# A change to a kernel

A Trainium2 kernel in Tile for eight cores. Each change is traced through the code before it is run; then its result is given, and at the end why.

## The reference

~~~python
import numpy as np
import jax
import jax.numpy as jnp
def _softmax(x, axis=-1):
    return jax.nn.softmax(x, axis=axis)
def _gelu(x):
    return jax.nn.gelu(x, approximate=True)
def _silu(x):
    return jax.nn.silu(x)
def _sigmoid(x):
    return jax.nn.sigmoid(x)
def _layernorm(x, axis=-1, eps=1e-5):
    m = jnp.mean(x, axis=axis, keepdims=True)
    v = jnp.var(x, axis=axis, keepdims=True)
    return (x - m) / jnp.sqrt(v + eps)
def _scatter_add(tgt, idx, src, axis=0):
    return tgt.at[idx].add(src)
def _segment_sum(src, seg, n):
    return jax.ops.segment_sum(src, seg, n)
kernel_name = 'mk_conv_preact_d1_conv_nchw128_9bf02f'
def setup_float32(seed: int = 0):
    np.random.seed(seed)
    _w = jnp.asarray
    def _rec_inputs():
        import jax
        import jax.numpy as jnp
        _gk = jax.random.key(0)
        x = -0.000296 + 1 * jax.random.normal(jax.random.fold_in(_gk, 1), (160, 128, 32, 32), jnp.float32)
        return x
    x = _rec_inputs()
    def _L0_conv_setup():
        import jax, jax.numpy as jnp
        import numpy as np
        N = 5
        IN_CH = 128
        OUT_CH = 128
        K = 3
        STRIDE = 1
        PAD = 1
        RES_DENOS = (3.0, 5.0)
        def _ste_floor(v):
            return v + jax.lax.stop_gradient(jnp.floor(v) - v)
        key = jax.random.key(0)
        kx, ku = jax.random.split(key)
        D = IN_CH * OUT_CH * K * K
        x = jax.random.normal(kx, (160, IN_CH, 32, 32), dtype=jnp.float32)
        U = jax.random.normal(ku, (N, D), dtype=jnp.float32) * jnp.sqrt(2.0 / D).astype(jnp.float32)
        return {'x': x, 'U': U}
    _L0_conv_all = _L0_conv_setup()
    _L0_conv_in = {k: v for k, v in _L0_conv_all.items() if k in ('U', )}
    del _L0_conv_all
    return {
        "x": x,
        "L0_conv_U": _L0_conv_in["U"],
    }
def reference_float32(x, L0_conv_U):
    import jax
    import jax.numpy as jnp
    def _L0_conv_ref(x, U):
        import jax, jax.numpy as jnp
        import numpy as np
        N = 5
        IN_CH = 128
        OUT_CH = 128
        K = 3
        STRIDE = 1
        PAD = 1
        RES_DENOS = (3.0, 5.0)
        def _ste_floor(v):
            return v + jax.lax.stop_gradient(jnp.floor(v) - v)
        beta = jnp.max(U)
        alpha = jnp.min(U)
        s1 = (beta - alpha) / RES_DENOS[0]
        v1 = s1 * _ste_floor(U / s1)
        s2 = s1 / RES_DENOS[1]
        v2 = s2 * _ste_floor((U - v1) / s2)
        w = (v1 + v2).reshape(OUT_CH * N, IN_CH, K, K)
        B, C, H, W = x.shape
        xb = x.reshape(B // N, N * C, H, W)
        act = jax.lax.conv_general_dilated(xb, w, window_strides=(STRIDE, STRIDE), padding=[(PAD, PAD), (PAD, PAD)], dimension_numbers=('NCHW', 'OIHW', 'NCHW'), feature_group_count=N)
        b2, c2, h2, w2 = act.shape
        return act.reshape(b2 * N, c2 // N, h2, w2)
    def _gn(v, G=32, eps=1e-5):
        B_, C_, H_, W_ = v.shape
        g = v.reshape(B_, G, C_ // G, H_, W_)
        m = jnp.mean(g, axis=(2, 3, 4), keepdims=True)
        s = jnp.var(g, axis=(2, 3, 4), keepdims=True)
        return ((g - m) / jnp.sqrt(s + eps)).reshape(v.shape)
    def _ln_c(v, eps=1e-6):
        m = jnp.mean(v, axis=1, keepdims=True)
        s = jnp.var(v, axis=1, keepdims=True)
        return (v - m) / jnp.sqrt(s + eps)
    def _ln_t(v, eps=1e-5):
        m = jnp.mean(v, axis=-1, keepdims=True)
        s = jnp.var(v, axis=-1, keepdims=True)
        return (v - m) / jnp.sqrt(s + eps)
    def _to_tokens(v):
        B_, C_, H_, W_ = v.shape
        return v.reshape(B_, C_, H_ * W_).transpose(0, 2, 1)
    def _from_tokens(t, like):
        B_, C_, H_, W_ = like.shape
        return t.transpose(0, 2, 1).reshape(B_, C_, H_, W_)
    x = x + _L0_conv_ref(_gn(x), L0_conv_U)
    return x
def setup_inputs():
    return {k: jnp.asarray(v).astype(jnp.bfloat16) for k, v in setup_float32(0).items()}
def reference(**inputs):
    out = reference_float32(**{k: v.astype(jnp.float32) for k, v in inputs.items()})
    return jax.tree.map(lambda v: v.astype(jnp.bfloat16), out)
~~~

## The kernel

This version passes the check below.

~~~python
import concourse.bass as bass
import concourse.tile as tile
from concourse import mybir
from concourse.libnrt import get_dma_mask_from_physical, logical_to_physical_core_id, PhysicalAddress
from concourse.masks import make_identity
BF = mybir.dt.bfloat16
F32 = mybir.dt.float32
ET = mybir.EngineType
ALU = mybir.AluOpType
ACTF = mybir.ActivationFunctionType
AX = mybir.AxisListType
N_ARMS = 256
COUNTS = (4, 4, 4, 5, 5)
SLOTS = 4
MAGIC = 1.5 * 2.0**23
N_WARM = 24
def input_shard_spec():
    return {}
POS = [(s, p) for s in range(5) for p in range(COUNTS[s])]
FIRST = [sum(COUNTS[:s]) for s in range(5)]
N_POS = len(POS)
MSGS = [[0], [0], [1]] + [[j, j + 1] for j in range(2, N_POS, 2)]
def image_of(rank, j):
    s, p = POS[j]
    shared = 7 * COUNTS[s]
    q = shared + p if rank == 0 else 7 * p + rank - 1
    if q >= 32:
        return None
    return 5 * q + s
def kernel(tc, ins, outs):
    nc = tc.nc
    x_d = ins["x"].rearrange("b c h w -> c b (h w)")
    u_d = ins["L0_conv_U"].rearrange("n (o k) -> n o k", o=128)
    out_d = outs[0].rearrange("b c h w -> c b (h w)")
    with (
        tc.sbuf_pool(name="keep", bufs=1) as keep,
        tc.sbuf_pool(name="work", bufs=3) as work,
        tc.psum_pool(name="ps_t", bufs=3) as ps_t,
        tc.psum_pool(name="ps_c", bufs=4) as ps_c,
        tc.psum_pool(name="ps_s", bufs=1) as ps_s,
        tc.manual_schedule(engines={ET.PE, ET.Activation, ET.DVE, ET.SP, ET.Pool}),
    ):
        recv = {
            (r, k): keep.tile([128, 2, 1024], BF, name=f"recv_{r}_{k}")
            for r in range(1, 8)
            for k in range(SLOTS)
        }
        xt = []
        for m, g in enumerate(MSGS):
            shape = [128, 512] if m < 2 else [128, len(g) * 1024]
            xt.append(keep.tile(shape, BF, name=f"x_{m}"))
        def half_of(j, h):
            if j == 0:
                return xt[h][:, :]
            m = 2 if j == 1 else 3 + (j - 2) // 2
            k = 0 if j == 1 else (j - 2) % 2
            return xt[m][:, 1024 * k + 512 * h : 1024 * k + 512 * h + 512]
        def whole(j):
            m = 2 if j == 1 else 3 + (j - 2) // 2
            k = 0 if j == 1 else (j - 2) % 2
            return xt[m][:, 1024 * k : 1024 * k + 1024]
        ut = [keep.tile([128, 1152], BF, name=f"u_{s}") for s in range(5)]
        wt = [keep.tile([128, 9, 128], BF, name=f"w_{s}") for s in range(5)]
        xp = [keep.tile([128, 34, 34], BF, name=f"xp_{i}") for i in range(4)]
        with tc.collective(
            replica_groups=[list(range(8))],
            shared_outs=[t[:] for t in recv.values()],
            sems=7 * SLOTS + 2,
        ) as cc:
            arrived = {(r, k): cc.sems[(r - 1) * SLOTS + k] for r, k in recv}
            ack = cc.sems[7 * SLOTS :]
            def load(j):
                for arm in tc.SwitchCoreId([ET.SP], n=N_ARMS):
                    for i in j:
                        b = image_of(arm.logical % 8, i)
                        if b is None:
                            continue
                        if i == 0:
                            for h in range(2):
                                nc.sync.dma_start(out=half_of(0, h), in_=x_d[:, b, 512 * h : 512 * h + 512])
                        else:
                            nc.sync.dma_start(out=whole(i), in_=x_d[:, b, :])
            nc.sync.dma_start(out=ut[0][:], in_=u_d[0])
            nc.scalar.dma_start(out=ut[1][:], in_=u_d[1])
            nc.scalar.dma_start(out=ut[2][:], in_=u_d[2])
            nc.scalar.dma_start(out=ut[4][:], in_=u_d[4])
            nc.sync.dma_start(out=ut[3][:], in_=u_d[3])
            warm = keep.tile([128, 512], BF, name="warm")
            nc.vector.memset(warm[:], 0.0)
            ones2 = keep.tile([2, 128], BF, name="ones2")
            nc.vector.memset(ones2[:], 1.0)
            half = keep.tile([128, 1], F32, name="half")
            nc.vector.memset(half[:], -0.5 + 2.0**-20)
            eps = keep.tile([128, 1], F32, name="eps")
            nc.vector.memset(eps[:], 1e-5)
            gmask = keep.tile([128, 128], F32, name="gmask")
            nc.vector.memset(gmask[:], 0.25)
            ident = keep.tile([128, 128], BF, name="ident")
            make_identity(nc, ident[:])
            g3 = gmask[:].rearrange("p (g k) -> p g k", k=4)
            nc.gpsimd.affine_select(
                out=g3, in_=g3, pattern=[[-4, 32], [0, 4]], compare_op=ALU.is_ge,
                fill=0.0, base=0, channel_multiplier=1,
            )
            nc.gpsimd.affine_select(
                out=g3, in_=g3, pattern=[[4, 32], [0, 4]], compare_op=ALU.is_ge,
                fill=0.0, base=3, channel_multiplier=-1,
            )
            for t in xp:
                nc.gpsimd.memset(t[:], 0.0)
            for j in range(N_POS):
                if any(image_of(r, j) is None for r in range(8)):
                    nc.gpsimd.memset(whole(j), 0.0)
            root = keep.tile([128, 1], F32, name="root")
            nc.scalar.activation(out=root[:], in_=eps[:], func=ACTF.Sqrt)
            load(range(N_POS))
            u3 = [u[:].rearrange("p (i t) -> p i t", t=9) for u in ut]
            stage = {}
            def w_turn(s, c):
                pw = ps_t.tile([128, 3, 128], F32, name="pw")
                for t in range(3):
                    nc.tensor.matmul(pw[:, t, :], lhsT=u3[s][:, :, 3 * c + t], rhs=ident[:], start=True, stop=True)
                stage[s, c] = pw
            def w_scale(s, c):
                tf = work.tile([128, 3, 128], F32, name="tf")
                pw = stage.pop((s, c))
                nc.scalar.activation(out=tf[:], in_=pw[:], func=ACTF.Identity, bias=half[:], scale=inv[:])
                stage[s, c] = tf
            def w_round(s, c):
                tf = stage.pop((s, c))
                nc.vector.tensor_scalar(
                    out=wt[s][:, 3 * c : 3 * c + 3, :], in0=tf[:], scalar1=MAGIC, scalar2=-MAGIC,
                    op0=ALU.add, op1=ALU.add,
                )
            def bn(j, mv, i):
                st = work.tile([128, 2, 6], F32, name="st")
                for h in range(2):
                    nc.vector.bn_stats(out=st[:, h, :], in_=half_of(j, h))
                nc.vector.bn_aggr(out=mv[:, i, :], in_=st[:])
            def second_moment(mv, n):
                sq = work.tile([128, n], F32, name="sq")
                nc.vector.tensor_tensor(out=sq[:], in0=mv[:, :, 0], in1=mv[:, :, 0], op=ALU.mult)
                nc.vector.tensor_tensor(out=mv[:, :, 1], in0=mv[:, :, 1], in1=sq[:], op=ALU.add)
            def spread(mvs, n):
                pg = ps_s.tile([128, n, 2], F32, name="pt")
                for i, mv in enumerate(mvs):
                    nc.tensor.matmul(pg[:], lhsT=gmask[:], rhs=mv[:], start=i == 0, stop=i == len(mvs) - 1)
                return pg
            def norm_of(pg, n):
                gm = work.tile([128, n, 2], F32, name="gm")
                nc.vector.tensor_copy(out=gm[:], in_=pg[:])
                var = work.tile([128, n], F32, name="var")
                nc.vector.tensor_tensor(out=var[:], in0=gm[:, :, 0], in1=gm[:, :, 0], op=ALU.mult)
                nc.vector.tensor_tensor(out=var[:], in0=gm[:, :, 1], in1=var[:], op=ALU.subtract)
                nc.vector.tensor_scalar(out=var[:], in0=var[:], scalar1=0.0, scalar2=None, op0=ALU.max)
                std = work.tile([128, n], F32, name="std")
                nc.scalar.activation(out=std[:], in_=var[:], func=ACTF.Sqrt, bias=eps[:])
                rstd = work.tile([128, n], F32, name="rstd")
                nc.vector.reciprocal(out=rstd[:], in_=std[:])
                nb = work.tile([128, n], F32, name="nb")
                nc.vector.scalar_tensor_tensor(
                    out=nb[:], in0=gm[:, :, 0], scalar=-1.0, in1=rstd[:], op0=ALU.mult, op1=ALU.mult
                )
                return [(rstd[:, i : i + 1], nb[:, i : i + 1]) for i in range(n)]
            def normalise(j, ab):
                pad = xp[j % len(xp)]
                if j == 0:
                    for h in range(2):
                        nc.scalar.activation(
                            out=pad[:, 1 + 16 * h : 17 + 16 * h, 1:33],
                            in_=half_of(0, h).rearrange("p (h w) -> p h w", w=32),
                            func=ACTF.Identity, bias=ab[1], scale=ab[0],
                        )
                else:
                    nc.scalar.activation(
                        out=pad[:, 1:33, 1:33], in_=whole(j).rearrange("p (h w) -> p h w", w=32),
                        func=ACTF.Identity, bias=ab[1], scale=ab[0],
                    )
            for i in range(N_WARM):
                pd = ps_c.tile([128, 512], F32, name="ps")
                nc.tensor.matmul(pd[:], lhsT=warm[:, :128], rhs=warm[:], start=True, stop=True)
            for c in range(3):
                w_turn(0, c)
            mx = keep.tile([128, 1152], BF, name="mx")
            mn = keep.tile([128, 1152], BF, name="mn")
            for s in range(1, 5):
                for dst, op in ((mx, ALU.max), (mn, ALU.min)):
                    a = ut[0] if s == 1 else dst
                    nc.vector.tensor_tensor(out=dst[:], in0=a[:], in1=ut[s][:], op=op)
            for n in (576, 288):
                for dst, op in ((mx, ALU.max), (mn, ALU.min)):
                    nc.vector.tensor_tensor(out=dst[:, :n], in0=dst[:, :n], in1=dst[:, n : 2 * n], op=op)
            mm = keep.tile([128, 2], BF, name="mm")
            nc.vector.tensor_reduce(out=mm[:, 0:1], in_=mx[:, :288], axis=AX.X, op=ALU.max)
            nc.vector.tensor_reduce(out=mm[:, 1:2], in_=mn[:, :288], axis=AX.X, op=ALU.min, negate=True)
            junk = keep.tile([128, 512], BF, name="junk")
            mv0 = []
            for h in range(2):
                mv = keep.tile([128, 1, 2], F32, name=f"mv0_{h}")
                nc.scalar.activation(
                    out=junk[:], in_=half_of(0, h), func=ACTF.Identity, scale=1.0 / 1024, accum_out=mv[:, 0, 0:1]
                )
                nc.scalar.activation(
                    out=junk[:], in_=half_of(0, h), func=ACTF.Square, scale=1.0 / 32, accum_out=mv[:, 0, 1:2]
                )
                mv0.append(mv)
            pg = spread(mv0, 1)
            pt = ps_c.tile([2, 128], F32, name="ps")
            nc.tensor.matmul(pt[:], lhsT=mm[:], rhs=ident[:], start=True, stop=True)
            norm = {0: norm_of(pg, 1)[0]}
            normalise(0, norm[0])
            rm = keep.tile([2, 1], BF, name="rm")
            nc.vector.tensor_reduce(out=rm[:], in_=pt[:], axis=AX.X, op=ALU.max)
            pr = ps_c.tile([128, 1], F32, name="ps")
            nc.tensor.matmul(pr[:], lhsT=ones2[:], rhs=rm[:], start=True, stop=True)
            s2 = keep.tile([128, 1], F32, name="s2")
            nc.vector.tensor_scalar(out=s2[:], in0=pr[:], scalar1=1.0 / 15.0, scalar2=None, op0=ALU.mult)
            inv = keep.tile([128, 1], F32, name="inv")
            nc.vector.reciprocal(out=inv[:], in_=s2[:])
            for c in range(3):
                w_scale(0, c)
                w_round(0, c)
            steps = [[] for _ in range(2 * N_POS)]
            box = {}
            def later(k, f, *a):
                steps[k].append(lambda: f(*a))
            def bn_into(key, js, i):
                if i == 0:
                    box[key] = work.tile([128, len(js), 2], F32, name="mv")
                bn(js[i], box[key], i)
                if i == len(js) - 1:
                    second_moment(box[key], len(js))
            def finish(key, js):
                pg = spread([box[key]], len(js))
                for j, ab in zip(js, norm_of(pg, len(js))):
                    norm[j] = ab
            def norm_late(j):
                normalise(j, norm[j])
            later(0, bn_into, "one", [1], 0)
            later(1, finish, "one", [1])
            later(1, norm_late, 1)
            for n in range((N_POS - 2) // 2):
                a, b = 2 * n + 2, 2 * n + 3
                k = 4 * n if n else 1
                later(k, bn_into, n, [a, b], 0)
                later(k + 1, bn_into, n, [a, b], 1)
                later(k + 2, finish, n, [a, b])
                later(k + 2, norm_late, a)
                later(4 * n + 3 if n else 4, norm_late, b)
            for s in range(1, 5):
                for c in range(3):
                    k = 2 * FIRST[s] - 6 + c
                    later(k, w_turn, s, c)
                    later(k, w_scale, s, c)
                    later(k + 1, w_round, s, c)
            for j in range(N_POS):
                s, _ = POS[j]
                pad = xp[j % len(xp)]
                for h in range(2):
                    for f in steps[2 * j + h]:
                        f()
                    ps = ps_c.tile([128, 512], F32, name="ps")
                    for t in range(9):
                        dy, dx = divmod(t, 3)
                        nc.tensor.matmul(
                            ps[:].rearrange("p (h w) -> p h w", w=32), lhsT=wt[s][:, t, :],
                            rhs=pad[:, 16 * h + dy : 16 * h + dy + 16, dx : dx + 32],
                            start=t == 0, stop=t == 8,
                        )
                    half_x = half_of(j, h)
                    nc.vector.scalar_tensor_tensor(
                        out=half_x, in0=ps[:], scalar=s2[:], in1=half_x, op0=ALU.mult, op1=ALU.add
                    )
            def store(src, bs, m):
                if m < 2:
                    nc.sync.dma_start(out=out_d[:, bs[0], 512 * m : 512 * m + 512], in_=src)
                elif len(bs) == 2 and (bs[1] - bs[0]) > 0 and m > 2:
                    step = bs[1] - bs[0]
                    nc.sync.dma_start(
                        out=out_d[:, bs[0] : bs[1] + 1 : step, :], in_=src.rearrange("p (k n) -> p k n", k=2)
                    )
                else:
                    for i, b in enumerate(bs):
                        nc.sync.dma_start(out=out_d[:, b, :], in_=src[:, 1024 * i : 1024 * i + 1024])
            def images(r, m):
                return [b for b in (image_of(r, j) for j in MSGS[m]) if b is not None]
            def span(r, m):
                if m < 2:
                    return slice(0, 512)
                have = [i for i, j in enumerate(MSGS[m]) if image_of(r, j) is not None]
                return slice(1024 * have[0], 1024 * have[-1] + 1024) if have else None
            for arm in tc.SwitchCoreId([ET.Pool, ET.SP], n=N_ARMS):
                me = arm.logical % 8
                chip = arm.logical - me
                phys = lambda rank: PhysicalAddress.from_phys(
                    logical_to_physical_core_id(chip + rank, arm.node_id_4), node_id=arm.node_id_4
                )
                if me:
                    to = phys(0)
                    mask = get_dma_mask_from_physical(arm.pa.phys, to.phys)
                    for m in range(len(MSGS)):
                        at = span(me, m)
                        if at is None:
                            continue
                        if m >= SLOTS and m % 2 == 0:
                            cc.wait_inc(ack[m // 2 % 2], 1, block_collective=True)
                        k = m % SLOTS
                        cc.remote_dma(
                            recv[me, k][:].rearrange("p k n -> p (k n)")[:, at], xt[m][:, at],
                            remote_sem=arrived[me, k], pid=to.pnc, routing_id=to.rid, dma_engine_mask=mask,
                        )
                else:
                    cc.wait_entry_barrier(synchronizes=[recv[1, 0][:]])
                    for m in range(len(MSGS)):
                        bs = images(0, m)
                        if bs:
                            for i, b in enumerate(bs):
                                store(xt[m][:, :512] if m < 2 else xt[m][:, 1024 * i : 1024 * i + 1024], [b], m)
                        for r in range(1, 8):
                            bs = images(r, m)
                            if not bs:
                                continue
                            k = m % SLOTS
                            frm = phys(r)
                            mask = get_dma_mask_from_physical(frm.phys, arm.pa.phys)
                            cc.wait_inc(arrived[r, k], mask.bit_count(), acquire=[recv[r, k][:]])
                            store(recv[r, k][:].rearrange("p k n -> p (k n)")[:, span(r, m)], bs, m)
                            if m % 2 == 1 and m + SLOTS - 1 < len(MSGS) and images(r, m + SLOTS - 1):
                                back = get_dma_mask_from_physical(arm.pa.phys, frm.phys)
                                cc.remote_sem_update(
                                    ack[m // 2 % 2], pid=frm.pnc, routing_id=frm.rid,
                                    dma_engine_mask=back & -back,
                                    release=[recv[r, k - 1][:], recv[r, k][:]],
                                )
~~~

## The check

Each version is built for the chip and then run in the instruction-level simulator with its race detector on. The run must end, and the outputs must be finite and agree with the reference within bounds. A version can fail by a data race, a semaphore race, a deadlock, NaN or inf, wrong values, a read of memory that it has not written, or a refusal by the build. The simulator fills memory that was never written with NaN and refuses most reads of bytes that still belong to an earlier tile. Tile gives a tile its slot at its first write; tiles of one tag take their slots in the order in which the code first writes them, while other ready work may be reordered; a deadlock over slots is found when the kernel is built.

## Change 1, to the kernel above

~~~diff
--- before.py
+++ after.py
@@ -45,6 +45,7 @@
             for r in range(1, 8)
             for k in range(SLOTS)
         }
+        every = keep.tile([2, 8, 1], F32, name="every")
         xt = []
         for m, g in enumerate(MSGS):
             shape = [128, 512] if m < 2 else [128, len(g) * 1024]
@@ -64,15 +65,23 @@
         xp = [keep.tile([128, 34, 34], BF, name=f"xp_{i}") for i in range(4)]
         with tc.collective(
             replica_groups=[list(range(8))],
-            shared_outs=[t[:] for t in recv.values()],
-            sems=7 * SLOTS + 2,
+            shared_outs=[t[:] for t in recv.values()] + [every[:]],
+            sems=7 * SLOTS + 3,
         ) as cc:
             arrived = {(r, k): cc.sems[(r - 1) * SLOTS + k] for r, k in recv}
-            ack = cc.sems[7 * SLOTS :]
-            def load(j):
+            ack = cc.sems[7 * SLOTS : 7 * SLOTS + 2]
+            every_sem = cc.sems[7 * SLOTS + 2]
+            u_flat = ins["L0_conv_U"].rearrange("n k -> (n k)")
+            share = 5 * 128 * 1152 // 8
+            piece = keep.tile([128, share // 128], BF, name="piece")
+            def load(js, ranged=False):
                 for arm in tc.SwitchCoreId([ET.SP], n=N_ARMS):
-                    for i in j:
-                        b = image_of(arm.logical % 8, i)
+                    r = arm.logical % 8
+                    if ranged:
+                        mine = u_flat[r * share : (r + 1) * share].rearrange("(p f) -> p f", p=128)
+                        nc.sync.dma_start(out=piece[:], in_=mine)
+                    for i in js:
+                        b = image_of(r, i)
                         if b is None:
                             continue
                         if i == 0:
@@ -80,11 +89,8 @@
                                 nc.sync.dma_start(out=half_of(0, h), in_=x_d[:, b, 512 * h : 512 * h + 512])
                         else:
                             nc.sync.dma_start(out=whole(i), in_=x_d[:, b, :])
-            nc.sync.dma_start(out=ut[0][:], in_=u_d[0])
-            nc.scalar.dma_start(out=ut[1][:], in_=u_d[1])
-            nc.scalar.dma_start(out=ut[2][:], in_=u_d[2])
-            nc.scalar.dma_start(out=ut[4][:], in_=u_d[4])
-            nc.sync.dma_start(out=ut[3][:], in_=u_d[3])
+            def load_u(s):
+                nc.sync.dma_start(out=ut[s][:], in_=u_d[s])
             warm = keep.tile([128, 512], BF, name="warm")
             nc.vector.memset(warm[:], 0.0)
             ones2 = keep.tile([2, 128], BF, name="ones2")
@@ -95,6 +101,9 @@
             nc.vector.memset(eps[:], 1e-5)
             gmask = keep.tile([128, 128], F32, name="gmask")
             nc.vector.memset(gmask[:], 0.25)
+            for t in xp:
+                nc.vector.memset(t[:, 0:34:33, :], 0.0)
+                nc.vector.memset(t[:, :, 0:34:33], 0.0)
             ident = keep.tile([128, 128], BF, name="ident")
             make_identity(nc, ident[:])
             g3 = gmask[:].rearrange("p (g k) -> p g k", k=4)
@@ -106,14 +115,21 @@
                 out=g3, in_=g3, pattern=[[4, 32], [0, 4]], compare_op=ALU.is_ge,
                 fill=0.0, base=3, channel_multiplier=-1,
             )
-            for t in xp:
-                nc.gpsimd.memset(t[:], 0.0)
-            for j in range(N_POS):
-                if any(image_of(r, j) is None for r in range(8)):
-                    nc.gpsimd.memset(whole(j), 0.0)
             root = keep.tile([128, 1], F32, name="root")
             nc.scalar.activation(out=root[:], in_=eps[:], func=ACTF.Sqrt)
-            load(range(N_POS))
+            load([0], ranged=True)
+            load_u(0)
+            load([1])
+            load_u(1)
+            load([2])
+            load([3])
+            load([4])
+            load([5])
+            load_u(2)
+            for j in range(6, 8):
+                load([j])
+            load_u(3)
+            load_u(4)
             u3 = [u[:].rearrange("p (i t) -> p i t", t=9) for u in ut]
             stage = {}
             def w_turn(s, c):
@@ -121,10 +137,15 @@
                 for t in range(3):
                     nc.tensor.matmul(pw[:, t, :], lhsT=u3[s][:, :, 3 * c + t], rhs=ident[:], start=True, stop=True)
                 stage[s, c] = pw
-            def w_scale(s, c):
+            def w_scale(s, c, on_dve=False):
                 tf = work.tile([128, 3, 128], F32, name="tf")
                 pw = stage.pop((s, c))
-                nc.scalar.activation(out=tf[:], in_=pw[:], func=ACTF.Identity, bias=half[:], scale=inv[:])
+                if on_dve:
+                    nc.vector.tensor_scalar(
+                        out=tf[:], in0=pw[:], scalar1=inv[:], scalar2=half[:], op0=ALU.mult, op1=ALU.add
+                    )
+                else:
+                    nc.scalar.activation(out=tf[:], in_=pw[:], func=ACTF.Identity, bias=half[:], scale=inv[:])
                 stage[s, c] = tf
             def w_round(s, c):
                 tf = stage.pop((s, c))
@@ -176,54 +197,59 @@
                         out=pad[:, 1:33, 1:33], in_=whole(j).rearrange("p (h w) -> p h w", w=32),
                         func=ACTF.Identity, bias=ab[1], scale=ab[0],
                     )
-            for i in range(N_WARM):
-                pd = ps_c.tile([128, 512], F32, name="ps")
-                nc.tensor.matmul(pd[:], lhsT=warm[:, :128], rhs=warm[:], start=True, stop=True)
+            def warm_up(n):
+                for _ in range(n):
+                    pd = ps_c.tile([128, 512], F32, name="ps")
+                    nc.tensor.matmul(pd[:], lhsT=warm[:, :128], rhs=warm[:], start=True, stop=True)
+            warm_up(7)
+            mm = keep.tile([128, 2], BF, name="mm")
+            for i, op in enumerate((ALU.max, ALU.min)):
+                fold = keep.tile([128, 360], BF, name=f"fold_{i}")
+                nc.vector.tensor_tensor(out=fold[:], in0=piece[:, :360], in1=piece[:, 360:], op=op)
+                nc.vector.tensor_tensor(out=fold[:, :180], in0=fold[:, :180], in1=fold[:, 180:], op=op)
+                nc.vector.tensor_reduce(out=mm[:, i : i + 1], in_=fold[:, :180], axis=AX.X, op=op, negate=i == 1)
+            pt = ps_c.tile([2, 128], F32, name="ps")
+            nc.tensor.matmul(pt[:], lhsT=mm[:], rhs=ident[:], start=True, stop=True)
+            rm = keep.tile([2, 1], F32, name="rm")
+            nc.vector.tensor_reduce(out=rm[:], in_=pt[:], axis=AX.X, op=ALU.max)
+            cc.remote_dma_broadcast_einops(every[:], rm[:], remote_sem=every_sem, repeat="R p f -> S p R f")
+            cc.wait_inc(every_sem, 16, acquire=[every[:]])
+            for j in range(N_POS):
+                if any(image_of(r, j) is None for r in range(8)):
+                    nc.gpsimd.memset(whole(j).bitcast(F32), 0.0)
+            for j in range(8, N_POS):
+                load([j])
+            mv0 = keep.tile([128, 1, 2], F32, name="mv0")
+            bn(0, mv0, 0)
+            second_moment(mv0, 1)
+            warm_up(6)
             for c in range(3):
                 w_turn(0, c)
-            mx = keep.tile([128, 1152], BF, name="mx")
-            mn = keep.tile([128, 1152], BF, name="mn")
-            for s in range(1, 5):
-                for dst, op in ((mx, ALU.max), (mn, ALU.min)):
-                    a = ut[0] if s == 1 else dst
-                    nc.vector.tensor_tensor(out=dst[:], in0=a[:], in1=ut[s][:], op=op)
-            for n in (576, 288):
-                for dst, op in ((mx, ALU.max), (mn, ALU.min)):
-                    nc.vector.tensor_tensor(out=dst[:, :n], in0=dst[:, :n], in1=dst[:, n : 2 * n], op=op)
-            mm = keep.tile([128, 2], BF, name="mm")
-            nc.vector.tensor_reduce(out=mm[:, 0:1], in_=mx[:, :288], axis=AX.X, op=ALU.max)
-            nc.vector.tensor_reduce(out=mm[:, 1:2], in_=mn[:, :288], axis=AX.X, op=ALU.min, negate=True)
-            junk = keep.tile([128, 512], BF, name="junk")
-            mv0 = []
-            for h in range(2):
-                mv = keep.tile([128, 1, 2], F32, name=f"mv0_{h}")
-                nc.scalar.activation(
-                    out=junk[:], in_=half_of(0, h), func=ACTF.Identity, scale=1.0 / 1024, accum_out=mv[:, 0, 0:1]
-                )
-                nc.scalar.activation(
-                    out=junk[:], in_=half_of(0, h), func=ACTF.Square, scale=1.0 / 32, accum_out=mv[:, 0, 1:2]
-                )
-                mv0.append(mv)
-            pg = spread(mv0, 1)
-            pt = ps_c.tile([2, 128], F32, name="ps")
-            nc.tensor.matmul(pt[:], lhsT=mm[:], rhs=ident[:], start=True, stop=True)
+            pg = spread([mv0], 1)
             norm = {0: norm_of(pg, 1)[0]}
             normalise(0, norm[0])
-            rm = keep.tile([2, 1], BF, name="rm")
-            nc.vector.tensor_reduce(out=rm[:], in_=pt[:], axis=AX.X, op=ALU.max)
+            warm_up(6)
+            top = keep.tile([2, 1], BF, name="top")
+            nc.vector.tensor_reduce(out=top[:], in_=every[:].rearrange("p r f -> p (r f)"), axis=AX.X, op=ALU.max)
             pr = ps_c.tile([128, 1], F32, name="ps")
-            nc.tensor.matmul(pr[:], lhsT=ones2[:], rhs=rm[:], start=True, stop=True)
+            nc.tensor.matmul(pr[:], lhsT=ones2[:], rhs=top[:], start=True, stop=True)
             s2 = keep.tile([128, 1], F32, name="s2")
             nc.vector.tensor_scalar(out=s2[:], in0=pr[:], scalar1=1.0 / 15.0, scalar2=None, op0=ALU.mult)
             inv = keep.tile([128, 1], F32, name="inv")
             nc.vector.reciprocal(out=inv[:], in_=s2[:])
-            for c in range(3):
-                w_scale(0, c)
-                w_round(0, c)
+            w_scale(0, 0, on_dve=True)
+            w_scale(0, 1)
+            w_round(0, 0)
+            w_scale(0, 2)
+            w_round(0, 1)
+            w_round(0, 2)
             steps = [[] for _ in range(2 * N_POS)]
+            mids = [[] for _ in range(2 * N_POS)]
             box = {}
             def later(k, f, *a):
                 steps[k].append(lambda: f(*a))
+            def later_mid(k, f, *a):
+                mids[k].append(lambda: f(*a))
             def bn_into(key, js, i):
                 if i == 0:
                     box[key] = work.tile([128, len(js), 2], F32, name="mv")
@@ -244,8 +270,8 @@
                 k = 4 * n if n else 1
                 later(k, bn_into, n, [a, b], 0)
                 later(k + 1, bn_into, n, [a, b], 1)
-                later(k + 2, finish, n, [a, b])
-                later(k + 2, norm_late, a)
+                (later_mid if n else later)(k + 2, finish, n, [a, b])
+                (later_mid if n else later)(k + 2, norm_late, a)
                 later(4 * n + 3 if n else 4, norm_late, b)
             for s in range(1, 5):
                 for c in range(3):
@@ -261,6 +287,9 @@
                         f()
                     ps = ps_c.tile([128, 512], F32, name="ps")
                     for t in range(9):
+                        if t == 5:
+                            for f in mids[2 * j + h]:
+                                f()
                         dy, dx = divmod(t, 3)
                         nc.tensor.matmul(
                             ps[:].rearrange("p (h w) -> p h w", w=32), lhsT=wt[s][:, t, :],
~~~

### Trace

1. The hunks, in order.
- New `every` [2, 8, 1] F32, added to `shared_outs`; `sems` goes from 30 to 31.
- `ack` is cut to two semaphores; `every_sem` is index 30. New `piece` [128, 720] BF.
- `load` gains `ranged`, which loads an eighth of U per core. The five U loads move to SP, between image loads.
- DVE zeroes the `xp` borders, replacing whole Pool memsets. The Pool memset of absent images moves below the broadcast and is bitcast to F32.
- `w_scale` gains a DVE form.
- Warm-up splits into 7, 6 and 6. The max/min works on `piece`; partial maxima go through `every`. Position 0 uses `bn` in place of two activations per half.
- `rm` becomes F32; `top` is new. Round and scale of weight set 0 are reordered.
- `mids` runs some `finish` and `norm_late` calls before tap 5.

2. Does the eighth cover U? `share = 5 * 128 * 1152 // 8` = 737280 / 8 = 92160, and 92160 / 128 = 720. Core 0 reads [0, 92160), core 3 [276480, 368640), core 7 [645120, 737280). The union is all of U, with no gap. `piece[:, :360]` and `piece[:, 360:]` are both 360 wide. The second fold reads [0,180) and [180,360) and writes [0,180) exactly over `in0`, then 180 elements are reduced. `mm[:, 0]` is the maximum and `mm[:, 1]` the negated minimum. All U values are bf16, so BF outputs lose nothing.

3. Transposing: `pt` [2, 128] = `mm`ᵀ · `ident`, a plain fp32 product with one non-zero term per column. `rm` [2, 1] F32 holds the core's maximum and negated minimum, on partitions 0 and 1. `ident` is written by `make_identity` earlier in the text, so `pt` has its operand.

4. Who writes `every`? Only the broadcast `cc.remote_dma_broadcast_einops(every[:], rm[:], ... "R p f -> S p R f")`. Source ranks R land in the second axis, and `every` is p, R, f = 2, 8, 1; the shapes match `rm` as p, f = 2, 1. `top` reads all eight slots and reduces to [2, 1]; it equals the global pair, again exact in bf16. `ones2` [2, 128] against `top` [2, 1] gives beta − alpha on all 128 partitions, and 1/15 of that is s2, as in the reference.

5. Can the wait on `every_sem` pass early? Eight sources must share the count of 16, which is two each if the total is 16. Then 16 is reached only by all increments, and no smaller subset satisfies it. The number each source gives is inside the collective call and is not printed; 16 is consistent with a 16-engine broadcast divided among eight peers. Only this one wait uses index 30, and `arrived` spans 0 to 27 and `ack` 28 to 29, so no other increment meets it. `acquire=[every[:]]` is what orders the DVE read of `top` behind the arrival.

6. Does any core wait before it sends? The broadcast stands before the wait in every core's program, and its inputs are `piece`, `mm`, `pt`, `rm`, all local. No cycle across cores follows. Entry to the collective: a remote write into `every` precedes the printed `wait_entry_barrier`, which only core 0 executes. The other cores already call `remote_dma` with no printed barrier, so the sending calls' own barrier is unseen. No local instruction writes `every` earlier, so an early arrival would overwrite nothing and nothing would overwrite it.

7. Memsets against loads. `image_of` is None on core 0 for set 3, where q = 35 + p, and for set 4; that is j = 12 to 21. For sets 0 to 2, core 0 has q = 28 to 31, all present. Loads issued before the memsets are j = 0 to 7; loads after are 8 to 21. So every memset tile is loaded only after its memset, in program order, and the same bytes carry the dependency. The bitcast of 1024 bf16 gives 512 F32 words of zero, at 2048-byte multiples in tile `x_m`. The memset sits in SBUF, so Pool may write it.

8. `xp` borders: `0:34:33` gives rows 0 and 33, then columns 0 and 33. `normalise` writes rows 1 to 32 and columns 1 to 32; for j = 0, halves give 1 to 16 and 17 to 32. Tap windows read rows 16h+dy to 16h+dy+15, at most 33, and columns to 33. Every byte has a writer before position j convolves. Positions 4 and later rewrite only the interior, so the borders stay zero.

9. Position 0 statistics: `bn(0, mv0, 0)` runs `bn_stats` on both 512-wide halves, aggregates to mean and variance, and `second_moment` adds the squared mean. `gmask` at 0.25 averages four channels. `norm_of` then subtracts correctly. `mv0` is a keep tile with a single use.

10. DVE `w_scale`: `pw` in PSUM is the only tensor input, with two F32 [128, 1] scalars, which satisfies the one-dtype rule of the Trainium skill's page on DVE scalar operands. It computes pw·inv + half, the same as the activation. `tf` has 3 slots: allocations 0, 1, 2 are made with rounds 0, 1, 2 following, so no slot is awaited by something behind it. `pw` takes exactly three `ps_t` banks, each released by its scale.

11. PSUM `ps` tag: 7 warm, `pt`, 6 warm, 6 warm, `pr`, then the loop, rotating over four slots. A warm-up tile has no reader, so it is released by its matmul. `pt` is released by `rm`, which depends only on PE work ahead of it. `pr` waits on `top`; PE stalls there, but the broadcast does not need later PE work. Banks remain 3 + 4 + 1 = 8.

12. Does `mids` break an accumulation? At t = 5 the spread matmul goes to `ps_s`, a different bank from the open `ps` group, so its clear by `start` cannot reach that group: the Trainium skill's PSUM page gives one bank by quadrants as the region. For n = 1: bn at halves 4 and 5, finish and normalise of 4 in the middle of half 6, `norm_late` of 5 at step 7, first use of 4 at half 8. `xp[0]` was last read at half 1. For n = 9: bn at 36, 37, finish in 38, b at 39, use at 40 and 42. `norm` is always set before it is read.

13. DVE at half 6: the `gm` copy waits for the spread matmul, which waits only for bn already ahead on DVE. The four remaining taps do not wait on it, and the residual add for half 6 comes later. No loop forms.

14. U loads: `ut[0]` is read by `w_turn(0)`, `ut[1]` from half 2, `ut[4]` at half 28; all are written by SP before. Space falls: 4608 + 1024 bytes removed against 1440 + 1440 plus small tiles.

15. The riskiest new access is the read of `every` for `top`, closed by `cc.wait_inc(every_sem, 16, acquire=[every[:]])`, with the per-source share and the entry barrier unseen. No fault was found in the printed lines, so a pass is forecast.

Verdict before the run: it passes the check (chance of passing: 79 in 100).

### Result

The version passed the check.

## Why change 1 passed

A near version gave wrong values:

~~~text
AssertionError: relative error 6.325527e-01 > 2e-2
assert 0.6325526559237937 < 0.02
~~~

From that version to this one:

~~~diff
--- before.py
+++ after.py
@@ -131,6 +131,4 @@
             load_u(3)
             load_u(4)
-            for j in range(8, N_POS):
-                load([j])
             u3 = [u[:].rearrange("p (i t) -> p i t", t=9) for u in ut]
             stage = {}
@@ -219,5 +217,7 @@
             for j in range(N_POS):
                 if any(image_of(r, j) is None for r in range(8)):
-                    nc.gpsimd.memset(whole(j), 0.0)
+                    nc.gpsimd.memset(whole(j).bitcast(F32), 0.0)
+            for j in range(8, N_POS):
+                load([j])
             mv0 = keep.tile([128, 1, 2], F32, name="mv0")
             bn(0, mv0, 0)
~~~

The place that could most easily break is the zeroing of image tiles that some core lacks. `nc.gpsimd.memset(whole(j).bitcast(F32), 0.0)` runs on every core for each j where any rank's `image_of` is None, not only on the lacking core. Core 0 has None for j = 12 to 21 (sets 3 and 4, q from 35), so ten positions are zeroed on all cores.

It holds because `for j in range(8, N_POS): load([j])` stands after that loop. The loads come later in program order, so on cores that have the image they overwrite the zeros; Tile orders the two writes of the same bytes.

The near version had the loads of 8 to 21 before the memsets. The same dependency then kept the wrong order, with no race: the pixels of j = 12 to 21 were zeroed after loading. A zero image normalises to zero and adds zero, so its output is zero.

Sets 3 and 4 hold 64 of the 160 images, and if the relative error is a ratio of norms, losing them gives about the square root of 64/160, 0.63246, close to the message's 6.325527e-01. The `bitcast` writes the same zeros and cannot explain it. The rule, that a later write of the same bytes wins, comes from program order in the code under Tile's write-after-write tracking.

On a chip. No chip run of this version is shown, and a pass in the simulator leaves that open.

The trace in hindsight. The forecast was right. Step 7 decided it: it listed j = 12 to 21, put loads 8 to 21 after the memsets, and named program order as the guard; the near run shows that guard matters.

Step 1: "`ack` is cut to two semaphores": it already had two (30 − 28). Step 1 also says "The five U loads move to SP": those of `ut[0]` and `ut[3]` were on SP already, and only three moved. Step 3: "a plain fp32 product": `mm` and `ident` are BF; the output is F32.

Step 5 guessed "a 16-engine broadcast divided among eight peers"; in this kernel the `repeat=` push into the tile `every` adds 2 per sender, 16 in all from the eight cores, so its two each was right. Step 6 rested on an unseen barrier, and the pass shows no fault there in the simulator. Its question whether a core waits before it sends does not arise for this `cc.wait_inc`: without `block_collective=True` it executes nothing and holds no engine, and later accesses to `every`, here the read for `top`, wait for the count. Step 15 ranked the `every` read riskiest, whereas the near version broke at step 7's order.

To carry over. When a change moves a memset or a load of the same tile, check which cores run each and that the memset precedes the load in program order; dependency tracking preserves a wrong order without any race.
